# A change to a kernel

A Trainium2 kernel in raw Bass. Each change is traced through the code before it is run; then its result is given, and at the end why.

## The inputs

From the reference program:

~~~python
kernel_name = 'mk_rec_standalone_d1_rec_r8_ede5ce'
_drawn_inputs = setup_inputs
def setup_inputs(seed: int=0):
    np.random.seed(seed)
    _w = jnp.asarray
    def _rec_inputs():
        import jax
        import jax.numpy as jnp
        _rk = jax.random.key(seed)
        r_mask = jax.random.randint(jax.random.fold_in(_rk, 1), (512, 200), 0, 2, jnp.int32)
        return r_mask
    r_mask = _rec_inputs()
    def _L0_rec_setup():
        import jax, jax.numpy as jnp
        import numpy as np
        B, S, D = (512, 200, 64)
        POS_DIM = 2
        H1, H2 = (80, 40)
        NEG_INF = -1000000000.0
        key = jax.random.key(seed)
        ks = jax.random.split(key, 12)
        scale = lambda fan_in: 1.0 / np.sqrt(fan_in)
        return {'sequence_emb': jax.random.normal(ks[0], (B, S, D), dtype=jnp.float32), 'target_emb': jax.random.normal(ks[1], (B, D), dtype=jnp.float32), 'mask': jax.random.randint(ks[2], (B, S), 0, 2, dtype=jnp.int32), 'pos_emb': jax.random.normal(ks[3], (S, POS_DIM), dtype=jnp.float32) * 0.02, 'proj_w': jax.random.normal(ks[4], (D + POS_DIM, D), dtype=jnp.float32) * scale(D + POS_DIM), 'proj_b': jnp.zeros((D,), dtype=jnp.float32), 'w1': jax.random.normal(ks[5], (4 * D, H1), dtype=jnp.float32) * scale(4 * D), 'b1': jnp.zeros((H1,), dtype=jnp.float32), 'w2': jax.random.normal(ks[6], (H1, H2), dtype=jnp.float32) * scale(H1), 'b2': jnp.zeros((H2,), dtype=jnp.float32), 'w3': jax.random.normal(ks[7], (H2, 1), dtype=jnp.float32) * scale(H2), 'b3': jnp.zeros((1,), dtype=jnp.float32)}
    _L0_rec_all = _L0_rec_setup()
    _L0_rec_in = {k: v for k, v in _L0_rec_all.items() if k in ('sequence_emb', 'target_emb', 'pos_emb', 'proj_w', 'proj_b', 'w1', 'b1', 'w2', 'b2', 'w3', 'b3')}
    del _L0_rec_all
    return {'r_mask': r_mask, 'L0_rec_sequence_emb': _L0_rec_in['sequence_emb'], 'L0_rec_target_emb': _L0_rec_in['target_emb'], 'L0_rec_pos_emb': _L0_rec_in['pos_emb'], 'L0_rec_proj_w': _L0_rec_in['proj_w'], 'L0_rec_proj_b': _L0_rec_in['proj_b'], 'L0_rec_w1': _L0_rec_in['w1'], 'L0_rec_b1': _L0_rec_in['b1'], 'L0_rec_w2': _L0_rec_in['w2'], 'L0_rec_b2': _L0_rec_in['b2'], 'L0_rec_w3': _L0_rec_in['w3'], 'L0_rec_b3': _L0_rec_in['b3']}
def setup_inputs(seed=0):
    import zlib
    import numpy as np
    out = dict(_drawn_inputs(seed))
    spreads = {'L0_rec_proj_b': (0.0, 2.0), 'L0_rec_b1': (0.0, 2.0), 'L0_rec_b2': (0.0, 2.0)}
    factors = {'L0_rec_pos_emb': 64.0}
    for name, (base, spread) in spreads.items():
        noise = np.random.default_rng([zlib.crc32(name.encode()), seed]).standard_normal(out[name].shape)
        drawn = base * np.exp(spread * noise) if base else spread * noise
        out[name] = jnp.asarray(drawn.astype(out[name].dtype))
    for name, factor in factors.items():
        out[name] = (out[name] * factor).astype(out[name].dtype)
    return out
~~~

## The kernel

This version passes the check below.

~~~python
import concourse.bass as bass
from concourse import mybir
from contextlib import ExitStack
def din_attention_program(nc, r_mask, seq, target, pos_emb, proj_w, proj_b, w1, b1, w2, b2, w3, b3, out):
    fp32 = mybir.dt.float32
    i32 = mybir.dt.int32
    ALU = mybir.AluOpType
    ACT = mybir.ActivationFunctionType
    AX = mybir.AxisListType
    B, S, D = seq.shape
    H1, H2 = w2.shape
    POS = pos_emb.shape[1]
    P = 128
    Q = B // P
    NP = S // 2
    NQ = S // 4
    NGRP = S // 8
    BLK = 16
    NBLK = -(-S // BLK)
    TILE = 32
    NT = P // TILE
    PPT = BLK // 2 // NT
    SQ = B // TILE
    HALF = 64
    HB = H1 - HALF
    SHARED = NBLK - 3
    KEPT = {SHARED: 2, SHARED + 1: 1, SHARED + 2: 0}
    NEG_INF = -1000000000.0
    LOWEST = -3.0e38
    NX, NZA, NZB, NG, NE, RING, SQRING = 8, 4, 2, 12, 3, 2, 4
    FIRST = BLK // 4
    def steps_of(c):
        return min(BLK, S - c * BLK)
    def pairs_of(c):
        return steps_of(c) // 2
    def last_pair(c):
        return (c * BLK + steps_of(c)) // 2 - 1
    def block_of_last_group(g):
        c = g * 8 // BLK
        return c if 0 <= g < NGRP and 4 * g + 3 == last_pair(c) else None
    L2_LAG, L3_LAG, ST_LAG = 1, 2, 3
    seq_v = seq.rearrange("(q p) s d -> p q s d", p=P)
    seq_sq = seq.rearrange("(r k) (m i) (h d) -> i h r k m d", r=TILE, i=2, h=2)
    mask_v = r_mask.rearrange("(q p) s -> p q s", p=P)
    tgt_v = target.rearrange("(q p) d -> p q d", p=P)
    out_v = out.rearrange("(q p) d -> p q d", p=P)
    ctx = ExitStack()
    with ctx:
        ctx.enter_context(nc.allow_non_contiguous_dma(reason="squares of 32 features, small vectors, the position table"))
        def sb(name, shape, dt=fp32):
            return ctx.enter_context(nc.sbuf_tensor(name, shape, dt))
        def ps(name, n=512):
            return ctx.enter_context(nc.psum_tensor(name, [P, n], fp32))
        def sem(name):
            return ctx.enter_context(nc.semaphore(name))
        seq_sb = [sb(f"seq_sb{r}", [P, Q, BLK, D]) for r in range(RING)]
        squares = [sb(f"squares{r}", [P, SQ, 4, TILE]) for r in range(SQRING)]
        mask_i = sb("mask_i", [P, Q, S], i32)
        tgt_sb = sb("tgt_sb", [P, Q, D])
        pos_t = sb("pos_t", [POS, S])
        proj_t2 = sb("proj_t2", [D, 2, D])
        proj_p2 = sb("proj_p2", [POS, 2, D])
        proj_b2 = sb("proj_b2", [P, 1])
        w1_sb = sb("w1_sb", [P, 4, H1])
        w1a, w1b, w1c, w1d = (w1_sb[:, n, :] for n in range(4))
        b1_a = sb("b1_a", [1, 2, HALF])
        b1_b = sb("b1_b", [1, 8, HB])
        w2_raw = sb("w2_raw", [H1, H2])
        w2_two = sb("w2_two", [P, H2])
        b2_2 = sb("b2_2", [P, 1])
        w3_2 = sb("w3_2", [P, 1])
        b3_sb = sb("b3_sb", [P, 1])
        ident = sb("ident", [P, P])
        ones = sb("ones", [P, 1])
        first_act = sb("first_act", [P, 1])
        w_seq = sb("w_seq", [P, H1])
        wB = sb("wB", [P, 3, 2, HB])
        w_tgt2 = sb("w_tgt2", [P, P])
        tgt_t = sb("tgt_t", [D, 512])
        T2 = sb("T2", [P, 512])
        P_t = sb("P_t", [D, S])
        P_pair = sb("P_pair", [P, NP])
        UA = sb("UA", [P, 512])
        UB = sb("UB", [P, 512])
        b1_2 = sb("b1_2", [P, 2])
        VA = sb("VA", [P, S])
        VB = sb("VB", [P, NGRP])
        w2s = sb("w2s", [H1, 2, HALF])
        w2A = sb("w2A", [P, HALF])
        w2B = sb("w2B", [P, 2, HALF])
        repeat = sb("repeat", [H1, 8, HB])
        parity = sb("parity", [P, 2, 1])
        w3s = sb("w3s", [P, PPT, TILE])
        bias2 = sb("bias2", [P, 1])
        bias3 = sb("bias3", [P, 1])
        X1 = [sb(f"X1_{r}", [P, 4, 512]) for r in range(NX // 4)]
        X2 = [sb(f"X2_{r}", [P, 512]) for r in range(NX)]
        HidA = [sb(f"HidA{r}", [P, 2, 512]) for r in range(NZA)]
        HidB = [sb(f"HidB{r}", [P, 512]) for r in range(NZB)]
        G = [sb(f"G{r}", [P, 512]) for r in range(NG)]
        rows = [sb(f"rows{r}", [P, 512]) for r in range(2)]
        masked = [sb(f"masked{r}", [P, Q, BLK + 1]) for r in range(2)]
        shifted = [sb(f"shifted{r}", [P, Q, BLK + 1]) for r in range(2)]
        E = [sb(f"E{r}", [P, Q, BLK + 1]) for r in range(NE)]
        mix = sb("mix", [P, Q, BLK, D + 1])
        mix_v = [sb("mix_v0", [P, 3 * D * BLK]), sb("mix_v1", [P, 2 * D * BLK])]
        acc = sb("acc", [P, Q, D + 1])
        inv = sb("inv", [P, Q, 1])
        result = sb("result", [P, Q, D])
        pA = ps("pA", 1024)
        pB = ps("pB")
        pT = ps("pT")
        pL2_all = ps("pL2", 2048)
        pL2 = [pL2_all[:, i * 512:(i + 1) * 512] for i in range(4)]
        def bank3(c):
            return {NBLK - 2: pA[:, 512:1024]}.get(c, pL2[0])
        def bank_st(c):
            return {NBLK - 2: pA[:, 512:1024], NBLK - 1: pL2[1]}.get(c, pL2[0])
        sums = {NBLK - 2: pL2[2], NBLK - 1: pL2[3]}
        crossed = {NBLK - 2: pT, NBLK - 1: pL2[0]}
        s_seq = [sem(f"seq_loaded{r}") for r in range(RING)]
        s_sq = [sem(f"squares_loaded{r}") for r in range(SQRING)]
        s_first = [sem(f"first_quads_loaded{u}") for u in range(FIRST)]
        s_tgt = sem("target_loaded")
        s_proj = sem("projection_loaded")
        s_pos = sem("positions_loaded")
        s_w1 = sem("w1_loaded")
        s_pb = sem("projection_bias_loaded")
        s_small = sem("first_biases_loaded")
        s_w2 = sem("w2_loaded")
        s_late = sem("w3_and_biases_loaded")
        s_mask = sem("mask_loaded")
        s_zero = sem("columns_cleared")
        s_set = sem("gpsimd_setup")
        s_pset = sem("tensor_setup")
        s_vset = sem("vector_setup")
        s_aset = sem("scalar_setup")
        s_lifted = sem("quad_transposed_by_tensor")
        s_copied = sem("quad_copied_by_scalar")
        s_x1 = sem("quad_transposed")
        s_x2 = sem("products_written")
        s_l1a = sem("layer1_first_units_done")
        s_l1b = sem("layer1_last_units_done")
        s_za = sem("targets_added_first_units")
        s_zb = sem("targets_added_last_units")
        s_ha = sem("hidden1_first_units_done")
        s_hb = sem("hidden1_last_units_done")
        s_l2 = sem("layer2_done")
        s_g = sem("hidden2_done")
        s_l3 = sem("layer3_done")
        s_rows = sem("rows_copied")
        s_st = sem("scores_transposed")
        s_fill = sem("scores_preset")
        s_soft = sem("softmax_step")
        s_exp = sem("exp_done")
        s_mix = sem("block_read")
        s_tree = sem("sum_step")
        s_sum = sem("block_summed")
        s_exp_v = sem("exp_for_vector_done")
        s_part = sem("vector_sum_step")
        s_prod = sem("last_products_written")
        s_crossed = sem("crossed_sum_done")
        s_back = sem("crossed_sum_copied")
        s_added = sem("tensor_sum_done")
        s_last = sem("vector_last_step")
        s_fin = sem("final_step")
        s_out = sem("output_stored")
        SOFT, PART, LAST = 4, 6, 4
        TGT_T, W_SET, BIAS_SET = range(1, 4)
        T_SET, P_SET, UA_SET, UB_SET, B1_SET, V_SET = range(1, 7)
        IDENT_SET, CLEAR_SET, REPEAT_SET, W2_SET, W3_SET = 2, 3, 4, 7, 9
        TGT_TR, T_MM, P_MM, U_MM, V_MM, B1_MM, W2_MM, SUM_MM = range(1, 9)
        N_W1, N_SMALL, N_W2, N_LATE = 2, 2, 3, 5
        shared_bank = {SHARED: pT, SHARED + 1: pA[:, 0:512], SHARED + 2: pB}
        def exp_v(c):
            w, k = steps_of(c) + 1, Q - KEPT[c]
            return shared_bank[c][:, 0:k * w].rearrange("p (q x) -> p q x", q=k)
        def part_v(c):
            k = Q - KEPT[c]
            return shared_bank[c][:, 128:128 + k * (D + 1)].rearrange("p (q d) -> p q d", q=k)
        def products_v(c):
            n, k = steps_of(c), Q - KEPT[c]
            return mix_v[c - NBLK + 2][:, 0:k * n * D].rearrange("p (q s d) -> p q s d", q=k, s=n)
        block = ctx.enter_context(nc.Block())
        def load_first(queue, u):
            queue.dma_start(seq_sb[0][:, :, 4 * u:4 * u + 4, :], seq_v[:, :, 4 * u:4 * u + 4, :])\
                 .then_inc(s_first[u], 16)
        def natural_loaded(engine, c):
            if c == 0:
                for u in range(FIRST):
                    engine.wait_ge(s_first[u], 16)
            else:
                engine.wait_ge(s_seq[c % RING], 16 * ((c - 1) // RING + 1))
        def lifted_quad(u):
            return {0: pA, 1: pL2_all[:, 1024:2048], 2: pL2_all[:, 0:1024], 3: pL2_all[:, 1024:2048]}[u]
        def lifted_columns(u):
            return lifted_quad(u)[:, :].rearrange("p (m r k) -> p m k r", m=2, r=TILE)
        def quad_columns(u):
            return X1[u // 2][:, u % 2 * 2:u % 2 * 2 + 2, :].rearrange("p m (k r) -> p m k r", r=TILE)
        def x1_count(u):
            return 1 if u == 0 else u - FIRST + 2
        def load_squares(queue, g, j):
            i, h = divmod(j, 2)
            queue.dma_start(squares[g % SQRING][j * TILE:(j + 1) * TILE, :, :, :],
                            seq_sq[i, h, :, :, 4 * g:4 * g + 4, :]).then_inc(s_sq[g % SQRING], 16)
        @block.sync
        def _(sp):
            sp.dma_start(tgt_sb[:, :, :], tgt_v).then_inc(s_tgt, 16)
            sp.dma_start(proj_t2[:, :, :], proj_w[0:D, :].unsqueeze(1).to_broadcast([D, 2, D])).then_inc(s_proj, 16)
            load_first(sp, 0)
            sp.dma_start(w1_sb[0:D, :, :], w1.rearrange("(n d) h -> d n h", d=D)).then_inc(s_w1, 16)
            for u in range(1, FIRST):
                load_first(sp, u)
            for g in range(2, NGRP):
                if g >= SQRING + 2:
                    sp.wait_ge(s_x1, x1_count(2 * (g - SQRING) + 1))
                for j in range(4):
                    load_squares(sp, g, j)
                if g == 2:
                    sp.dma_start(mask_i[:, :, :], mask_v).then_inc(s_mask, 16)
                if g % 2 == 1 and g >= 5:
                    c = (g - 5) // 2
                    if c == 0:
                        continue
                    if c >= RING:
                        sp.wait_ge(s_mix, c - RING + 1)
                    sp.dma_start(seq_sb[c % RING][:, :, :, :], seq_v[:, :, c * BLK:(c + 1) * BLK, :])\
                      .then_inc(s_seq[c % RING], 16)
            for c in range((NGRP - 2 - 5) // 2 + 1, NBLK):
                sp.wait_ge(s_mix, c - RING + 1)
                if c - RING >= SHARED:
                    sp.wait_ge(s_part, 2)
                n = steps_of(c)
                sp.dma_start(seq_sb[c % RING][:, :, 0:n, :], seq_v[:, :, c * BLK:c * BLK + n, :])\
                  .then_inc(s_seq[c % RING], 16)
            sp.wait_ge(s_fin, 2)
            sp.dma_start(out_v, result[:, :, :]).then_inc(s_out, 16)
            sp.wait_ge(s_out, 16)
        @block.scalar
        def _(act):
            act.dma_start(proj_p2[:, :, :], proj_w[D:D + POS, :].unsqueeze(1).to_broadcast([POS, 2, D]))\
               .then_inc(s_pos, 16)
            act.dma_start(pos_t[:, :], pos_emb.rearrange("s j -> j s")).then_inc(s_pos, 16)
            act.dma_start(w1_sb[D:2 * D, :, :], w1.rearrange("(n d) h -> d n h", d=D)).then_inc(s_w1, 16)
            act.wait_ge(s_set, 1)
            nc.scalar.activation(first_act[:, :], ones[:, :], ACT.Tanh)
            act.wait_ge(s_pset, T_MM)
            nc.scalar.activation(T2[:, :], pT[:, :], ACT.Copy).then_inc(s_aset, 1)
            act.wait_ge(s_pset, P_MM)
            act.wait_ge(s_pb, 16 * 2)
            for h in range(2):
                half = slice(h * D, (h + 1) * D)
                nc.scalar.activation(P_pair[half, :], pB[half, h:S:2], ACT.Identity, bias=proj_b2[half, 0:1])
            nc.scalar.activation(P_t[:, :], pB[0:D, 0:S], ACT.Identity, bias=proj_b2[0:D, 0:1]).then_inc(s_aset, 1)
            def copy_quad(u):
                act.wait_ge(s_lifted, u + 1)
                nc.scalar.activation(quad_columns(u), lifted_columns(u), ACT.Copy).then_inc(s_copied, 1)
            act.wait_ge(s_pset, U_MM)
            nc.scalar.activation(UA[:, :], pL2[0], ACT.Copy).then_inc(s_aset, 1)
            copy_quad(1)
            nc.scalar.activation(UB[:, :], pL2[1], ACT.Copy).then_inc(s_aset, 1)
            act.wait_ge(s_pset, B1_MM)
            nc.scalar.activation(b1_2[:, :], pB[:, 240:242], ACT.Copy, scale=0.5).then_inc(s_aset, 1)
            act.wait_ge(s_aset, B1_SET)
            for h in range(2):
                half = slice(h * HALF, (h + 1) * HALF)
                nc.scalar.activation(VA[half, 0:S - 2 * h], pB[half, 256 + 2 * h:256 + S], ACT.Identity, scale=0.5,
                                     bias=b1_2[half, 0:1])
            nc.scalar.activation(VB[:, :], pB[:, 208:208 + NGRP], ACT.Identity, scale=0.5, bias=b1_2[:, 1:2])\
              .then_inc(s_aset, 1)
            copy_quad(2)
            def first_units(u):
                act.wait_ge(s_za, u + 1)
                if u == 0:
                    act.wait_ge(s_aset, V_SET)
                for i in range(2):
                    h = HidA[u % NZA][:, i, :]
                    last = nc.scalar.activation(h, h, ACT.Tanh, scale=0.5, bias=VA[:, 4 * u + i:4 * u + i + 1])
                last.then_inc(s_ha, 1)
            def second_layer(p):
                act.wait_ge(s_l2, p // 4 + 1)
                if p >= NG:
                    act.wait_ge(s_l3, (p - NG) * 2 // BLK + 1)
                if p == 0:
                    act.wait_ge(s_vset, BIAS_SET)
                nc.scalar.activation(G[p % NG][:, :], pL2[p % 4][:, :], ACT.Tanh, scale=0.5, bias=bias2[:, 0:1])\
                  .then_inc(s_g, 1)
            def copy_rows(c):
                act.wait_ge(s_l3, c + 1)
                if c >= 2:
                    act.wait_ge(s_st, c - 1)
                nc.scalar.activation(rows[c % 2][:, :].rearrange("p (r k) -> p r k", k=SQ),
                                     bank3(c)[:, :].rearrange("p (k r) -> p r k", r=TILE), ACT.Identity,
                                     bias=bias3[:, 0:1]).then_inc(s_rows, 1)
            def exponentials(c):
                act.wait_ge(s_soft, SOFT * c + 3)
                w = steps_of(c) + 1
                k = KEPT.get(c, Q)
                if k < Q:
                    if c > SHARED:
                        act.wait_ge(s_za, NQ)
                    nc.scalar.activation(exp_v(c), shifted[c % 2][:, k:Q, 0:w], ACT.Exp).then_inc(s_exp_v, 1)
                if k == 0:
                    return
                if c >= NE:
                    act.wait_ge(s_sum, c - NE + 1)
                nc.scalar.activation(E[c % NE][:, 0:k, 0:w], shifted[c % 2][:, 0:k, 0:w], ACT.Exp).then_inc(s_exp, 1)
            for n in range(NGRP + L2_LAG):
                g = n - L2_LAG
                if 0 <= g < NGRP:
                    act.wait_ge(s_zb, g + 1)
                    nc.scalar.activation(HidB[g % NZB][:, :], HidB[g % NZB][:, :], ACT.Tanh, scale=0.5,
                                         bias=VB[:, g:g + 1]).then_inc(s_hb, 1)
                c = block_of_last_group(n - ST_LAG)
                if c is not None and c < NBLK - 2:
                    exponentials(c)
                c = block_of_last_group(n - L3_LAG)
                if c is not None and c < NBLK - 2:
                    copy_rows(c)
                if n < NGRP:
                    first_units(2 * n)
                if n == 0:
                    copy_quad(3)
                if 0 <= g < NGRP:
                    for j in range(4):
                        second_layer(4 * g + j)
                if n < NGRP:
                    first_units(2 * n + 1)
            copy_rows(NBLK - 2)
            copy_rows(NBLK - 1)
            exponentials(NBLK - 2)
            exponentials(NBLK - 1)
            for c in (NBLK - 2, NBLK - 1):
                k = Q - KEPT[c]
                act.wait_ge(s_crossed, c - SHARED)
                nc.scalar.activation(rows[c % 2][:, 0:k * D], crossed[c][:, 0:k * D], ACT.Copy).then_inc(s_back, 1)
        @block.tensor
        def _(pe):
            def warm(count, bank=pA[:, 512:1024]):
                for _ in range(count):
                    nc.tensor.matmul(bank[:, 0:P], ident[:, :], ident[:, :], start=True, stop=True)
            pe.wait_ge(s_set, 2)
            warm(3)
            pe.wait_ge(s_tgt, 16)
            for q in range(Q):
                last = nc.tensor.transpose(pA[0:D, q * P:(q + 1) * P], tgt_sb[:, q, :], ident[:, :])
            last.then_inc(s_pset, 1)
            warm(2)
            pe.wait_ge(s_vset, TGT_T)
            pe.wait_ge(s_proj, 16)
            nc.tensor.matmul(pT[:, :], proj_t2[:, :, :].rearrange("k a m -> k (a m)"), tgt_t[:, :],
                             start=True, stop=True).then_inc(s_pset, 1)
            pe.wait_ge(s_pos, 16 * 2)
            nc.tensor.matmul(pB[:, 0:S], proj_p2[:, :, :].rearrange("k a m -> k (a m)"), pos_t[:, :],
                             start=True, stop=True).then_inc(s_pset, 1)
            def lift_quad(u):
                pe.wait_ge(s_first[u], 16)
                to = lifted_quad(u)
                for m in range(2):
                    for q in range(Q):
                        last = nc.tensor.transpose(to[:, m * 512 + q * P:m * 512 + (q + 1) * P],
                                                   seq_sb[0][:, q, 4 * u + 2 * m:4 * u + 2 * m + 2, :]
                                                   .rearrange("p s d -> p (s d)"), ident[:, :])
                last.then_inc(s_lifted, 1)
            def setup_layer1_bias():
                pe.wait_ge(s_small, 16 * N_SMALL)
                nc.tensor.matmul(pB[:, 240:241], b1_a[:, :, :].rearrange("k a m -> k (a m)"), ones[0:1, :],
                                 start=True, stop=True)
                nc.tensor.matmul(pB[:, 241:242], b1_b[:, :, :].rearrange("k a m -> k (a m)"), ones[0:1, :],
                                 start=True, stop=True).then_inc(s_pset, 1)
            def wB_2d(n):
                return wB[:, n, :, :].rearrange("k a m -> k (a m)")
            def setup_biases():
                pe.wait_ge(s_aset, P_SET)
                nc.tensor.matmul(pB[:, 256:256 + S], w_tgt2[0:D, :], P_t[:, :], start=True, stop=True)
                for j in range(4):
                    last = nc.tensor.matmul(pB[32 * j:32 * j + 32, 208:208 + NGRP], wB_2d(2),
                                            P_pair[:, j:NP:4], start=True, stop=True)
                last.then_inc(s_pset, 1)
            def setup_targets():
                pe.wait_ge(s_vset, W_SET)
                pe.wait_ge(s_aset, T_SET)
                nc.tensor.matmul(pL2[0], w_tgt2[0:D, :], T2[0:D, :], start=True, stop=True)
                nc.tensor.matmul(pL2[1], w_tgt2[D:2 * D, :], T2[D:2 * D, :], start=True, stop=True)\
                  .then_inc(s_pset, 1)
            def setup_layer2():
                pe.wait_ge(s_aset, V_SET)
                pe.wait_ge(s_set, REPEAT_SET)
                pe.wait_ge(s_w2, 16 * N_W2)
                nc.tensor.matmul(pB[:, 0:H2], repeat[HALF:H1, :, :].rearrange("k a m -> k (a m)"),
                                 w2_raw[HALF:H1, :], start=True, stop=True).then_inc(s_pset, 1)
                pe.wait_ge(s_set, W3_SET)
                nc.tensor.matmul(pB[:, 48:49], w2s[:, :, :].rearrange("k a m -> k (a m)"), ones[0:H1, :],
                                 start=True, stop=True)
                nc.tensor.matmul(pB[:, 56:57], w3s[0:H2, 0, 0:1].to_broadcast([H2, P]), ones[0:H2, :],
                                 start=True, stop=True).then_inc(s_pset, 1)
            def x1(p):
                return X1[p // 4 % 2][:, p % 4, :]
            def x2(p):
                return X2[p % NX][:, :]
            def layer1_first(u):
                if u == 0:
                    pe.wait_ge(s_x1, x1_count(0))
                else:
                    pe.wait_ge(s_x2, 2 * u + 2)
                    pe.wait_ge(s_za, u)
                for w, x in ((w_seq[:, 0:HALF], x1), (w1_sb[:, 3, 0:HALF], x2)):
                    if u == 0 and x is x2:
                        pe.wait_ge(s_x2, 2)
                    for k in range(2):
                        for i in range(2):
                            half = slice(i * D, (i + 1) * D)
                            last = nc.tensor.matmul(pA[k * HALF:(k + 1) * HALF, i * 512:(i + 1) * 512], w[half, :],
                                                    x(2 * u + k)[half, :], start=(x is x1), stop=(x is x2))
                last.then_inc(s_l1a, 1)
            def layer1_last(g):
                if g >= 1:
                    pe.wait_ge(s_zb, g)
                else:
                    pe.wait_ge(s_vset, BIAS_SET)
                for n, x in ((0, x1), (1, x2)):
                    for j in range(4):
                        last = nc.tensor.matmul(pB[32 * j:32 * j + 32, :], wB_2d(n), x(4 * g + j),
                                                start=(n == 0), stop=(n == 1))
                last.then_inc(s_l1b, 1)
            def layer2_first(g):
                if g >= 1:
                    pe.wait_ge(s_g, 4 * g)
                else:
                    pe.wait_ge(s_vset, BIAS_SET)
                    pe.wait_ge(s_copied, FIRST - 1)
                for k in range(2):
                    u = 2 * g + k
                    pe.wait_ge(s_ha, u + 1)
                    for i in range(2):
                        for r in range(2):
                            half = slice(r * HALF, (r + 1) * HALF)
                            nc.tensor.matmul(pL2[2 * k + r][i * HALF:(i + 1) * HALF, :], w2A[half, :],
                                             HidA[u % NZA][half, i, :], start=True, stop=False)
            def layer2_last(g):
                pe.wait_ge(s_hb, g + 1)
                for j in range(4):
                    quarter = slice(32 * j, 32 * j + 32)
                    last = nc.tensor.matmul(pL2[j][:, :], w2B[quarter, :, :].rearrange("k a m -> k (a m)"),
                                            HidB[g % NZB][quarter, :], start=False, stop=True)
                last.then_inc(s_l2, 1)
            def layer3(c, groups):
                if c >= NBLK - 2:
                    pe.wait_ge(s_za, NQ)
                pe.wait_ge(s_g, last_pair(c) + 1)
                per = pairs_of(c) // NT
                for k in range(per):
                    for j in range(NT):
                        p = c * BLK // 2 + k * NT + j
                        last = nc.tensor.matmul(bank3(c)[j * TILE:(j + 1) * TILE, :], w3s[:, k, :], G[p % NG][:, :],
                                                start=(k == 0), stop=(k == per - 1))
                last.then_inc(s_l3, 1)
            def transpose_scores(c):
                pe.wait_ge(s_rows, c + 1)
                for q in range(Q):
                    last = nc.tensor.transpose(bank_st(c)[:, q * P:(q + 1) * P], rows[c % 2][:, q * P:(q + 1) * P],
                                               ident[:, :])
                last.then_inc(s_st, 1)
            warm(4, pL2[2])
            lift_quad(0)
            setup_targets()
            lift_quad(1)
            def add_products(c, part):
                n, k = steps_of(c) // 2, Q - KEPT[c]
                pe.wait_ge(s_prod, 2 * (c - SHARED - 1) + part + 1)
                if c == NBLK - 2:
                    pe.wait_ge(s_part, PART)
                for x in range(part * n, part * n + n):
                    for h in range(2):
                        half = slice(h * HALF, (h + 1) * HALF)
                        there = slice((1 - h) * HALF, (2 - h) * HALF)
                        bank = sums[c][half, 0:k * D] if x % 2 == 0 else crossed[c][there, 0:k * D]
                        last = nc.tensor.matmul(bank.rearrange("p (q d) -> p q d", q=k), ident[half, half],
                                                products_v(c)[half, :, x, :], start=(x < 2),
                                                stop=(x == 2 * n - 1))
                if part == 1:
                    last.then_inc(s_crossed, 1)
            def bring_back(c):
                k = Q - KEPT[c]
                pe.wait_ge(s_back, c - SHARED)
                for h in range(2):
                    half = slice(h * HALF, (h + 1) * HALF)
                    there = slice((1 - h) * HALF, (2 - h) * HALF)
                    last = nc.tensor.matmul(sums[c][there, 0:k * D], ident[half, half], rows[c % 2][half, 0:k * D],
                                            start=False, stop=True)
                last.then_inc(s_added, 1)
            def keep_clock(count):
                for _ in range(count):
                    nc.tensor.matmul(sums[NBLK - 1][:, :], ident[:, :], X2[0][:, :], start=True, stop=True)
            for n in range(NGRP + L2_LAG):
                c = block_of_last_group(n - L3_LAG)
                if c is not None and n < NGRP:
                    layer3(c, n)
                if n < NGRP:
                    layer1_first(2 * n)
                if n == 0:
                    setup_biases()
                    setup_layer1_bias()
                    pe.wait_ge(s_aset, UB_SET)
                    lift_quad(2)
                    setup_layer2()
                g = n - L2_LAG
                c = block_of_last_group(n - ST_LAG)
                if c is not None:
                    pe.wait_ge(s_soft, SOFT * (c + 1))
                c = block_of_last_group(n - L3_LAG)
                if c is not None and n < NGRP:
                    pe.wait_ge(s_rows, c + 1)
                if 0 <= g < NGRP:
                    layer2_first(g)
                if n == NGRP - 1:
                    layer2_last(g)
                if n < NGRP:
                    layer1_first(2 * n + 1)
                if n == 0:
                    pe.wait_ge(s_copied, 1)
                    lift_quad(3)
                if 0 <= g < NGRP and n != NGRP - 1:
                    layer2_last(g)
                if n < NGRP:
                    layer1_last(n)
                    if c is not None:
                        pe.wait_ge(s_g, 4 * g + 1)
                        transpose_scores(c)
            layer3(NBLK - 2, NGRP)
            layer3(NBLK - 1, NGRP)
            transpose_scores(NBLK - 2)
            transpose_scores(NBLK - 1)
            keep_clock(2)
            add_products(NBLK - 2, 0)
            add_products(NBLK - 2, 1)
            add_products(NBLK - 1, 0)
            bring_back(NBLK - 2)
            add_products(NBLK - 1, 1)
            bring_back(NBLK - 1)
        @block.gpsimd
        def _(pool):
            nc.gpsimd.memset(ones[:, :], 1.0)
            nc.gpsimd.memset(ident[:, :], 0.0).then_inc(s_set, 1)
            pool.wait_ge(s_set, 1)
            nc.gpsimd.affine_select(out=ident[:, :], in_=ident[:, :], compare_op=ALU.not_equal, fill=1.0, base=0,
                                    pattern=[[-1, P]], channel_multiplier=1).then_inc(s_set, 1)
            for h in range(2):
                pool.dma_start(proj_b2[h * D:(h + 1) * D, :], proj_b.rearrange("(d a) -> d a", a=1)).then_inc(s_pb, 16)
            b1_row = b1.rearrange("(a h) -> a h", a=1)
            pool.dma_start(b1_a[:, :, :], b1_row[:, 0:HALF].unsqueeze(1).to_broadcast([1, 2, HALF])).then_inc(s_small, 16)
            pool.dma_start(b1_b[:, :, :], b1_row[:, HALF:H1].unsqueeze(1).to_broadcast([1, 8, HB])).then_inc(s_small, 16)
            pool.dma_start(w2_raw[:, :], w2).then_inc(s_w2, 16)
            for h in range(2):
                pool.dma_start(w2_two[h * HALF:(h + 1) * HALF, :], w2[0:HALF, :]).then_inc(s_w2, 16)
            pool.wait_ge(s_zero, 1)
            for h in range(2):
                pool.dma_start(b2_2[h * HALF:h * HALF + H2, :], b2.rearrange("(h a) -> h a", a=1)).then_inc(s_late, 16)
                pool.dma_start(w3_2[h * HALF:h * HALF + H2, :], w3).then_inc(s_late, 16)
            pool.dma_start(b3_sb[:, :], b3.rearrange("(a b) -> a b", a=1).to_broadcast([P, 1])).then_inc(s_late, 16)
            nc.gpsimd.memset(w2s[:, :, :], 0.0)
            nc.gpsimd.memset(w2A[:, :], 0.0)
            nc.gpsimd.memset(w3s[:, :, :], 0.0).then_inc(s_set, 1)
            pool.wait_ge(s_set, CLEAR_SET)
            nc.gpsimd.tensor_copy(repeat[HALF:H1, :, :], ident[HALF:H1, HALF:H1].unsqueeze(1).to_broadcast([HB, 8, HB]))\
              .then_inc(s_set, 1)
            pool.wait_ge(s_set, REPEAT_SET)
            pool.wait_ge(s_w2, 16 * N_W2)
            nc.gpsimd.tensor_scalar(w2A[:, 0:H2], w2_two[:, :], 0.5, None, ALU.mult).then_inc(s_set, 1)
            for i in range(2):
                pool.wait_ge(s_set, REPEAT_SET + 1 + i)
                nc.gpsimd.tensor_scalar(w2s[:, i, 0:H2], w2_raw[:, :], 0.5, None, ALU.mult).then_inc(s_set, 1)
            pool.wait_ge(s_late, 16 * N_LATE)
            flat = w3s[:, :, :].rearrange("p k c -> p (k c)")
            for i in range(2):
                half = slice(i * HALF, i * HALF + H2)
                pool.wait_ge(s_set, W2_SET + i)
                nc.gpsimd.tensor_scalar(flat[half, i::TILE + 2], w3_2[half, :].to_broadcast([H2, PPT]), 0.5, None,
                                        ALU.mult).then_inc(s_set, 1)
            pool.wait_ge(s_set, W3_SET)
            for r in range(2):
                nc.gpsimd.memset(masked[r][:, :, 1:BLK + 1], NEG_INF).then_inc(s_fill, 1)
            nc.gpsimd.memset(acc[:, :, :], 0.0).then_inc(s_tree, 1)
            steps = 1
            for c in range(NBLK - 1):
                n = steps_of(c)
                e = E[c % NE]
                pool.wait_ge(s_exp, c + 1)
                natural_loaded(pool, c)
                if c == 0:
                    pool.wait_ge(s_tree, steps)
                else:
                    pool.wait_ge(s_sum, c)
                if c + 2 < NBLK:
                    nc.gpsimd.memset(masked[c % 2][:, :, 1:BLK + 1], NEG_INF).then_inc(s_fill, 1)
                k = KEPT.get(c, Q)
                nc.gpsimd.tensor_tensor(mix[:, 0:k, 0:n, 0:D], seq_sb[c % RING][:, 0:k, 0:n, :],
                                        e[:, 0:k, 1:n + 1].unsqueeze(3).to_broadcast([P, k, n, D]), ALU.mult)\
                  .then_inc(s_mix, 1)
                nc.gpsimd.tensor_copy(mix[:, 0:k, 0:n, D], e[:, 0:k, 1:n + 1]).then_inc(s_tree, 1)
                nc.gpsimd.tensor_tensor(acc[:, 0:k, :], acc[:, 0:k, :], e[:, 0:k, 0:1].to_broadcast([P, k, D + 1]),
                                        ALU.mult).then_inc(s_tree, 1)
                steps += 2
                pool.wait_ge(s_mix, c + 1)
                while n > 1:
                    n //= 2
                    pool.wait_ge(s_tree, steps)
                    nc.gpsimd.tensor_tensor(mix[:, 0:k, 0:n, :], mix[:, 0:k, 0:n, :], mix[:, 0:k, n:2 * n, :], ALU.add)\
                      .then_inc(s_tree, 1)
                    steps += 1
                pool.wait_ge(s_tree, steps)
                nc.gpsimd.tensor_tensor(acc[:, 0:k, :], acc[:, 0:k, :], mix[:, 0:k, 0, :], ALU.add).then_inc(s_sum, 1)
        @block.vector
        def _(dve):
            nc.vector.memset(b2_2[:, :], 0.0)
            nc.vector.memset(w3_2[:, :], 0.0).then_inc(s_zero, 1)
            nc.vector.memset(wB[:, :, :, :], 0.0).then_inc(s_zero, 1)
            nc.vector.memset(w2B[:, :, :], 0.0)
            nc.vector.memset(masked[0][:, :, 0:1], LOWEST)
            def transpose_quad(u):
                g, k = divmod(u, 2)
                dve.wait_ge(s_sq[g % SQRING], 64 * ((g - 2) // SQRING + 1))
                dve.wait_ge(s_l1b, g - 1)
                source = squares[g % SQRING][:, :, 2 * k:2 * k + 2, :].rearrange("p k m d -> p m k d")
                nc.vector.transpose(X1[g % 2][:, 2 * k:2 * k + 2, :], source).then_inc(s_x1, 1)
            def products(u):
                if 0 < u < FIRST:
                    dve.wait_ge(s_copied, u)
                else:
                    dve.wait_ge(s_x1, x1_count(u))
                for p in (2 * u, 2 * u + 1):
                    if p >= NX:
                        dve.wait_ge(s_l1b, (p - NX) // 4 + 1)
                    nc.vector.scalar_tensor_tensor(out=X2[p % NX][:, :], in0=pT[:, :], scalar=P_pair[:, p:p + 1],
                                                   in1=X1[p // 4 % 2][:, p % 4, :], op0=ALU.add, op1=ALU.mult)\
                      .then_inc(s_x2, 1)
            dve.wait_ge(s_pset, TGT_TR)
            nc.vector.tensor_copy(tgt_t[:, :].rearrange("d (k r) -> d k r", r=TILE),
                                  pA[0:D, 0:512].rearrange("d (r k) -> d k r", k=SQ)).then_inc(s_vset, 1)
            dve.wait_ge(s_set, 2)
            nc.vector.tensor_reduce(parity[:, :, :], ident[:, :].rearrange("p (j i h) -> p i j h", j=4, i=2), AX.XY,
                                    ALU.add).then_inc(s_zero, 1)
            dve.wait_ge(s_w1, 16 * N_W1)
            for h, n, h0, h1 in ((0, 2, 0, HALF), (1, 8, HALF, H1)):
                half = slice(h * D, (h + 1) * D)
                nc.vector.tensor_tensor(w_tgt2[half, :].rearrange("p (n h) -> p n h", n=n),
                                        w1_sb[half, 0, h0:h1].unsqueeze(1).to_broadcast([D, n, h1 - h0]),
                                        w1_sb[half, 2, h0:h1].unsqueeze(1).to_broadcast([D, n, h1 - h0]), ALU.add)
            nc.vector.tensor_tensor(w_seq[:, :], w1b, w1c, ALU.subtract)
            dve.wait_ge(s_zero, 2)
            for h in range(2):
                half = slice(h * D, (h + 1) * D)
                nc.vector.tensor_tensor(wB[half, 0, h, :], w1_sb[half, 1, HALF:H1], w1_sb[half, 2, HALF:H1],
                                        ALU.subtract)
                nc.vector.tensor_copy(wB[half, 1, h, :], w1_sb[half, 3, HALF:H1])
                last = nc.vector.tensor_tensor(wB[half, 2, h, :], w1_sb[half, 0, HALF:H1], w1_sb[half, 2, HALF:H1],
                                               ALU.add)
            last.then_inc(s_vset, 1)
            dve.wait_ge(s_lifted, 1)
            nc.vector.tensor_copy(quad_columns(0), lifted_columns(0)).then_inc(s_x1, 1)
            dve.wait_ge(s_aset, P_SET)
            products(0)
            products(1)
            def layer2_weights():
                dve.wait_ge(s_zero, 3)
                dve.wait_ge(s_pset, SUM_MM)
                for i in range(2):
                    nc.vector.tensor_scalar(w2B[:, i, 0:H2], pB[:, 0:H2], parity[:, i, :], 0.5, ALU.mult, ALU.mult)
                nc.vector.tensor_scalar(bias2[:, :], pB[:, 48:49], b2_2[:, 0:1], 0.5, ALU.add, ALU.mult)
                nc.vector.tensor_tensor(bias3[:, :], pB[:, 56:57], b3_sb[:, :], ALU.add).then_inc(s_vset, 1)
            def share_products(c, x):
                n, q0 = steps_of(c), KEPT[c]
                k = Q - q0
                prod = mix_v[1][:, 0:k * D * n].rearrange("p (q d s) -> p q s d", q=k, d=D)
                dve.wait_ge(s_exp_v, c - SHARED + 1)
                natural_loaded(dve, c)
                nc.vector.tensor_tensor(prod[:, x:x + 1, :, :], seq_sb[c % RING][:, q0 + x:q0 + x + 1, 0:n, :],
                                        exp_v(c)[:, x:x + 1, 1:n + 1].unsqueeze(3).to_broadcast([P, 1, n, D]),
                                        ALU.mult).then_inc(s_part, 1)
            def share_sum(c):
                n, q0 = steps_of(c), KEPT[c]
                k = Q - q0
                e, part = exp_v(c), part_v(c)
                prod = mix_v[1][:, 0:k * D * n].rearrange("p (q d s) -> p q d s", q=k, d=D)
                dve.wait_ge(s_sum, c)
                nc.vector.tensor_tensor(acc[:, q0:Q, :], acc[:, q0:Q, :], e[:, :, 0:1].to_broadcast([P, k, D + 1]),
                                        ALU.mult).then_inc(s_part, 1)
                nc.vector.tensor_reduce(part[:, :, D:D + 1], e[:, :, 1:n + 1], AX.X, ALU.add).then_inc(s_part, 1)
                dve.wait_ge(s_part, k)
                nc.vector.tensor_reduce(part[:, :, 0:D], prod, AX.X, ALU.add).then_inc(s_part, 1)
                dve.wait_ge(s_part, PART - 1)
                nc.vector.tensor_tensor(acc[:, q0:Q, :], acc[:, q0:Q, :], part, ALU.add).then_inc(s_part, 1)
            def last_products(c, part):
                n, q0 = steps_of(c), KEPT[c]
                k = Q - q0
                dve.wait_ge(s_exp_v, c - SHARED + 1)
                natural_loaded(dve, c)
                if c == NBLK - 1:
                    dve.wait_ge(s_part, PART)
                x = slice(part * n // 2, (part + 1) * n // 2)
                nc.vector.tensor_tensor(products_v(c)[:, :, x, :], seq_sb[c % RING][:, q0:Q, x, :],
                                        exp_v(c)[:, :, 1 + x.start:1 + x.stop].unsqueeze(3)
                                        .to_broadcast([P, k, n // 2, D]), ALU.mult).then_inc(s_prod, 1)
            def last_sums(c):
                n, q0 = steps_of(c), KEPT[c]
                k = Q - q0
                done = LAST * (c - SHARED - 1)
                e, part = exp_v(c), part_v(c)
                if c == SHARED + 1:
                    dve.wait_ge(s_part, PART)
                else:
                    dve.wait_ge(s_last, done)
                dve.wait_ge(s_sum, c)
                nc.vector.tensor_reduce(part[:, :, D:D + 1], e[:, :, 1:n + 1], AX.X, ALU.add).then_inc(s_last, 1)
                nc.vector.tensor_tensor(acc[:, q0:Q, :], acc[:, q0:Q, :], e[:, :, 0:1].to_broadcast([P, k, D + 1]),
                                        ALU.mult).then_inc(s_last, 1)
                dve.wait_ge(s_last, done + 2)
                nc.vector.tensor_tensor(acc[:, q0:Q, D:D + 1], acc[:, q0:Q, D:D + 1], part[:, :, D:D + 1], ALU.add)\
                  .then_inc(s_last, 1)
                dve.wait_ge(s_added, c - SHARED)
                nc.vector.tensor_tensor(acc[:, q0:Q, 0:D], acc[:, q0:Q, 0:D],
                                        sums[c][:, 0:k * D].rearrange("p (q d) -> p q d", q=k), ALU.add)\
                  .then_inc(s_last, 1)
            def softmax_step(c):
                n = steps_of(c)
                x = n // NT
                scores = bank_st(c)[:, :].rearrange("p (q j k i) -> p k q j i", q=Q, j=NT, i=2)
                new_max = bank_st(c)[:, :].rearrange("p (q x) -> p q x", q=Q)[:, :, TILE - 1:TILE]
                dve.wait_ge(s_st, c + 1)
                dve.wait_ge(s_fill, c + 1)
                if c == 0:
                    dve.wait_ge(s_mask, 16)
                for k in range(x // 2):
                    last = nc.vector.copy_predicated(
                        masked[c % 2][:, :, 1 + 8 * k:9 + 8 * k].rearrange("p q (j i) -> p q j i", j=NT),
                        mask_i[:, :, c * BLK + 8 * k:c * BLK + 8 * k + 8].rearrange("p q (j i) -> p q j i", j=NT),
                        scores[:, k, :, :, :])
                last.then_inc(s_soft, 1)
                dve.wait_ge(s_soft, SOFT * c + 1)
                nc.vector.tensor_reduce(new_max, masked[c % 2][:, :, 0:n + 1], AX.X, ALU.max).then_inc(s_soft, 1)
                dve.wait_ge(s_soft, SOFT * c + 2)
                if c >= 2:
                    dve.wait_ge(s_exp, c - 1)
                nc.vector.tensor_tensor(shifted[c % 2][:, :, 0:n + 1], masked[c % 2][:, :, 0:n + 1],
                                        new_max.to_broadcast([P, Q, n + 1]), ALU.subtract).then_inc(s_soft, 1)
                nc.vector.tensor_copy(masked[(c + 1) % 2][:, :, 0:1], new_max).then_inc(s_soft, 1)
            def targets_first(u):
                dve.wait_ge(s_l1a, u + 1)
                if u >= NZA:
                    dve.wait_ge(s_l2, (u - NZA) // 2 + 1)
                nc.vector.tensor_tensor(HidA[u % NZA][:, :, :], pA[:, :].rearrange("p (i b) -> p i b", i=2),
                                        UA[:, :].unsqueeze(1).to_broadcast([P, 2, 512]), ALU.add).then_inc(s_za, 1)
            def targets_last(g):
                dve.wait_ge(s_l1b, g + 1)
                if g >= NZB:
                    dve.wait_ge(s_l2, g - NZB + 1)
                nc.vector.tensor_tensor(HidB[g % NZB][:, :], pB[:, :], UB[:, :], ALU.add).then_inc(s_zb, 1)
            dve.wait_ge(s_aset, UB_SET)
            targets_first(0)
            for n in range(NGRP):
                if 0 <= n - 1 < NGRP:
                    targets_last(n - 1)
                c = block_of_last_group(n - ST_LAG)
                if c is not None:
                    softmax_step(c)
                if 0 < n and n + 1 < NGRP:
                    transpose_quad(2 * n + 2)
                if 0 < n < NGRP:
                    targets_first(2 * n)
                if n == 0:
                    layer2_weights()
                if n + 1 < NGRP:
                    products(2 * n + 2)
                if n == 0:
                    targets_first(1)
                if 0 < n and n + 1 < NGRP:
                    transpose_quad(2 * n + 3)
                if n == NGRP - 1:
                    share_products(SHARED, 0)
                if 0 < n < NGRP:
                    targets_first(2 * n + 1)
                if n + 1 < NGRP:
                    products(2 * n + 3)
            targets_last(NGRP - 1)
            share_products(SHARED, 1)
            share_sum(SHARED)
            softmax_step(NBLK - 2)
            last_products(NBLK - 2, 0)
            softmax_step(NBLK - 1)
            last_products(NBLK - 2, 1)
            last_products(NBLK - 1, 0)
            last_products(NBLK - 1, 1)
            last_sums(NBLK - 2)
            last_sums(NBLK - 1)
            dve.wait_ge(s_last, 2 * LAST)
            nc.vector.reciprocal(inv[:, :, :], acc[:, :, D:D + 1]).then_inc(s_fin, 1)
            dve.wait_ge(s_fin, 1)
            nc.vector.tensor_tensor(result[:, :, :], acc[:, :, 0:D], inv[:, :, :].to_broadcast([P, Q, D]), ALU.mult)\
              .then_inc(s_fin, 1)
_INS = ['r_mask', 'L0_rec_sequence_emb', 'L0_rec_target_emb', 'L0_rec_pos_emb', 'L0_rec_proj_w', 'L0_rec_proj_b',
        'L0_rec_w1', 'L0_rec_b1', 'L0_rec_w2', 'L0_rec_b2', 'L0_rec_w3', 'L0_rec_b3']
def kernel(**inputs):
    import numpy as _np
    import concourse.bacc as _bacc
    from concourse import mybir as _mybir
    from concourse.bass_utils import run_bass_kernel_spmd as _run
    nc = _bacc.Bacc("TRN2", target_bir_lowering=False, num_devices=1)
    arrays, args = {}, []
    for name in _INS:
        a = _np.ascontiguousarray(inputs[name])
        arrays[f"in_{name}"] = a
        args.append(nc.dram_tensor(f"in_{name}", a.shape, _mybir.dt.from_np(a.dtype), kind="ExternalInput").ap())
    b, _, d = inputs['L0_rec_sequence_emb'].shape
    out = nc.dram_tensor("out_dram", (b, d), _mybir.dt.float32, kind="ExternalOutput").ap()
    din_attention_program(nc, *args, out)
    r = _run(nc, [arrays], core_ids=[0])
    return r.results[0]["out_dram"]
~~~

## The check

Each version is built for the chip and then run in the instruction-level simulator with its race detector on. The run must end, and the outputs must be finite and agree with the reference within bounds. A version can fail by a data race, a semaphore race, a deadlock, NaN or inf, wrong values, a read of memory that it has not written, or a refusal by the build. The simulator fills memory that was never written with NaN and refuses most reads of bytes that still belong to an earlier tile.

## Change 1, to the kernel above

~~~diff
--- before.py
+++ after.py
@@ -447,9 +447,9 @@
             def layer3(c, groups):
                 if c >= NBLK - 2:
                     pe.wait_ge(s_za, NQ)
-                pe.wait_ge(s_g, last_pair(c) + 1)
                 per = pairs_of(c) // NT
                 for k in range(per):
+                    pe.wait_ge(s_g, c * BLK // 2 + (k + 1) * NT)
                     for j in range(NT):
                         p = c * BLK // 2 + k * NT + j
                         last = nc.tensor.matmul(bank3(c)[j * TILE:(j + 1) * TILE, :], w3s[:, k, :], G[p % NG][:, :],
~~~

### Trace

1. The diff has one hunk, in `layer3`. The single wait `pe.wait_ge(s_g, last_pair(c) + 1)` ahead of the loop is removed. Inside `for k in range(per)` a wait `pe.wait_ge(s_g, c * BLK // 2 + (k + 1) * NT)` is added. It touches semaphore `s_g`, the reads of `G[p % NG]`, and the first write to `bank3(c)`, which is `pL2[0]` except for c = 11, where it is `pA[:, 512:1024]`.

2. Constants: S = 200 and BLK = 16, so NBLK = 13; NT = 4; NGRP = 25. A full block has 8 pairs, so `per` = 2. Block 12 has 8 steps, 4 pairs and `per` = 1.

3. Are the `G` reads still covered? Pair p raises `s_g` to p + 1, with the scalar engine as its only incrementer, in order. For c = 0, k = 0 the wait is 4 and the reads are G[0..3]; for k = 1 the wait is 8 and the reads are G[4..7]. For c = 5, k = 0 the wait is 44, covering pairs 40 to 43. For c = 12 the wait is 96 + 4 = 100, and the old value was 99 + 1 = 100. Each read follows its own tanh, so the data side is sound, and the single producer leaves no semaphore ambiguity.

4. Did the old wait also guard the destination bank? `second_layer(p)` reads `pL2[p % 4]` and then increments `s_g`. Pairs with p % 4 == 0 therefore read `pL2[0]`, the same bank that layer 3 writes for c ≤ 10 and c = 12.

5. Trip c = 0: `block_of_last_group(n - L3_LAG)` gives 0 when the group is 1, so n = 3. In the previous iteration, n = 2, g = 1, the tensor queue ran `layer2_first(1)`, `layer1_first(5)`, `layer2_last(1)` and `layer1_last(2)`. `layer2_last(1)` put pair 4's pre-activations in `pL2[0]` and raised `s_l2` to 2. The scalar engine reads them in `second_layer(4)`, after `act.wait_ge(s_l2, p // 4 + 1)`, and raises `s_g` to 5.

6. At n = 3 `layer3(0)` comes first in the iteration. Its k = 0 wait is now `s_g >= 4`. `layer2_first(1)` had already waited `pe.wait_ge(s_g, 4 * g)`, also 4, so the new wait adds nothing. The next matmul uses `start=(k == 0)` and writes all 512 columns of `pL2[0]`, on partitions 0 to 31, then the other three quarters. The old wait of 8 implied pair 4's read was finished; 4 does not.

7. Could another wait order the read before this write? After `layer2_last(1)` only `layer1_last(2)` stands between. It waits `pe.wait_ge(s_zb, g)` with g = 2, reached by `targets_last(1)` on the vector engine. That instruction waits `s_l1b >= 2`; with g = 1 < NZB it has no `s_l2` wait. Nothing there depends on `second_layer(4)`. `layer1_first(5)` was issued before `layer2_last(1)`, so its waits on `s_x2` and `s_za` cannot follow a read that starts only after `s_l2` = 2. `if c >= NBLK - 2` skips the `s_za` wait. No path closes it.

8. A middle trip repeats it: c = 5, n = 13. `layer3(5)` waits 44 while pair 44's read of `pL2[0]` produces the 45th increment. `layer1_last(12)` waits `s_zb >= 12`; `targets_last(11)` waits `s_l2 >= 10` and `s_l1b >= 12`, and still nothing comes from `second_layer(44)`.

9. The Trainium skill's PSUM page states that two engines on one bank and quadrant at once collide in hardware and are not arbitrated, so both the bytes and the bank are unprotected. Timing may let the scalar engine finish first, since `layer1_last` runs eight 512-column matmuls in between, but that is luck and not an order; the scalar queue also runs `first_units(2 * n)` ahead of the pair.

10. The last blocks: c = 11 writes `pA[:, 512:1024]`, guarded by `s_za` ≥ NQ, and `second_layer` does not read that bank. c = 12 keeps its old wait value. Both are clean.

11. Does the order of waits risk a hang? Every new value is at most the old one, so no wait becomes harder to meet. The matmul operands are unchanged, so the build has nothing new to refuse.

12. Ranking: the unordered write of `pL2[0]` against the scalar read of pair 8c + 4 exists from c = 0, on every schedule. Overwritten pre-activations would also give wrong values, but only on some timings. The race detector is expected to report the conflict first.

Verdict before the run: it fails with a data race (chance of passing: 4 in 100).

### Result

The version failed with a data race.

~~~text
PsumBankConflict: PSUM bank conflict (core 0): Activation READ(pL2) and the earlier PE WRITE(pL2) both use PSUM bank 4, partitions 0-31, and nothing orders them: the earlier instruction is PE instruction #156 and engine Activation is only synchronized with PE instructions through #147.
Prior Instruction I-998 :  PE Matmult wait:S[hidden2_done]>=4 out=[dt.float32@pL2_set:[[2048, 32], [1, 512]]] in=[dt.float32@G0_set:[[512, 128], [1, 512]], dt.float32@w3s_set:[[64, 128], [1, 32]]] start_tensor_calc=True stop_tensor_calc=False tile_size=(128, 32) tile_position=(0, 0) 
Current Instruction I-257 : ACT Activation wait:S[layer2_done]>=2 out=[dt.float32@G4_set:[[512, 128], [1, 512]]] in=[dt.float32@pL2_set:[[2048, 128], [1, 512]], dt.float32@bias2_set:[[1, 128], [1, 1]], 0.5, 0] func=ActivationFunctionType.Tanh  update:S[hidden2_done]++1
~~~

## Trying a fix

Step 6 found this: PE #156 is layer3(0)'s first write to bank 4 (pL2[0]), after `hidden2_done` >= 4; Activation I-257 is pair 4's tanh into G4, the fifth increment. The added wait must count pair 8c + 4, capped at block 12's total of 100.

~~~diff
--- before.py
+++ after.py
@@ -450,5 +450,5 @@
                 per = pairs_of(c) // NT
                 for k in range(per):
-                    pe.wait_ge(s_g, c * BLK // 2 + (k + 1) * NT)
+                    pe.wait_ge(s_g, min(c * BLK // 2 + (k + 1) * NT, last_pair(c)) + 1)
                     for j in range(NT):
                         p = c * BLK // 2 + k * NT + j
~~~

For k = 0 a full block now waits for 8c + 5, so the last read of pL2[0] before layer3(c) precedes its first write. For k = 1 the cap gives 8c + 8, and block 12 gets 100, so no count exceeds the old one and no new deadlock arises. Pairs 8c + 5 to 8c + 7 read other banks. What remains is a hidden dependence of the first four matmuls on the old wait, which seems unlikely. Chance of passing: 94 in 100.

The patched version passed the check.

The pass confirms the order for every block as the check sees it; the patched version was not run on a chip. The patch cures the fault and keeps a wait per `k`, giving up one tanh of overlap at `k = 0`. In block 11 it waits for 93, where 92 would serve the `G` reads, because that block writes `pA[:, 512:1024]`. Block 12 waits for 100, as before the change.

## Why change 1 failed

The removed `last_pair(c) + 1` protected the bank as well as the `G` tiles: a count that covers the tiles to be read need not cover the last reader of the bank to be overwritten. The Trainium skill's PSUM page says a TensorE write and a ScalarE read on one bank and quadrant at once raise `PSUM_COLLISION` and return wrong data. Scores could also replace layer-2 sums before they are read, so a chip would be harmed when the timing allows it (not run).

The trace in hindsight. The decisive step is 6, and step 7 closed the other routes; the message agrees with both. The result bears out step 9: the eight matmuls of `layer1_last` in between give no order. The patched version passes with the same `c = 12` wait of 100 and the same `c = 11` bank, both of which step 10 called clean. How often a chip would collide was not measured.

To carry over. When a wait on a consumer's semaphore is split or lowered, list every buffer it guarded: here the count covered both the `G` tiles to be read and the PSUM bank about to be overwritten, whose last reader raises the same semaphore one step later.
